# A change to a kernel

A Trainium2 kernel in raw Bass. Each change is traced through the code before it is run; then its result is given, and at the end why.

## The inputs

From the reference program:

~~~python
kernel_name = 'mk_vit_tower_cls_d4_tok_img1024_r4_e944b1'
~~~

The reference program's inputs, by name, type and shape:

~~~text
x: float32 [8, 256, 256, 1]
cls_tok: float32 [1, 1, 256]
L0_tok_Wa: float32 [1024, 1]
L0_tok_ba: float32 [1]
L0_tok_Wd1: float32 [3072, 3]
L0_tok_bd1: float32 [3]
L0_tok_Wd2: float32 [12288, 3]
L0_tok_bd2: float32 [3]
L0_tok_Wd3: float32 [49152, 3]
L0_tok_bd3: float32 [3]
L0_attn_Wk: float32 [64, 256]
L0_attn_Wv: float32 [64, 256]
L0_attn_Wq: float32 [64, 256]
L0_attn_Wg: float32 [1, 256]
L0_attn_bg: float32 [1]
L0_attn_Wo: float32 [256, 64]
L0_ffn_norm_scale: float32 [256]
L0_ffn_w_router: float32 [8, 256]
L0_ffn_w_up: float32 [8, 1024, 256]
L0_ffn_w_down: float32 [8, 256, 512]
L1_attn_Wq_down: float32 [256, 1024]
L1_attn_Wk_down: float32 [256, 1024]
L1_attn_Wv_down: float32 [256, 1024]
L1_attn_Wq_up_c: float32 [64, 8]
L1_attn_Wq_up_e: float32 [64, 8]
L1_attn_Wk_up_c: float32 [64, 8]
L1_attn_Wk_up_e: float32 [64, 8]
L1_attn_Wv_up: float32 [64, 16]
L1_attn_Wc: float32 [256, 256]
L1_ffn_w_router: float32 [16, 256]
L1_ffn_gate_up_proj: float32 [16, 256, 1024]
L1_ffn_down_proj: float32 [16, 512, 256]
L1_ffn_w_gate: float32 [512, 256]
L1_ffn_w_up: float32 [512, 256]
L1_ffn_w_down: float32 [256, 512]
L2_attn_Win_f: float32 [1024, 256]
L2_attn_convw_f: float32 [512, 4]
L2_attn_convb_f: float32 [512]
L2_attn_Wx_f: float32 [80, 512]
L2_attn_Wdt_f: float32 [512, 16]
L2_attn_bdt_f: float32 [512]
L2_attn_Alog_f: float32 [512, 32]
L2_attn_Dp_f: float32 [512]
L2_attn_Wout_f: float32 [256, 512]
L2_attn_ln_g_f: float32 [256]
L2_attn_ln_b_f: float32 [256]
L2_attn_Win_b: float32 [1024, 256]
L2_attn_convw_b: float32 [512, 4]
L2_attn_convb_b: float32 [512]
L2_attn_Wx_b: float32 [80, 512]
L2_attn_Wdt_b: float32 [512, 16]
L2_attn_bdt_b: float32 [512]
L2_attn_Alog_b: float32 [512, 32]
L2_attn_Dp_b: float32 [512]
L2_attn_Wout_b: float32 [256, 512]
L2_attn_ln_g_b: float32 [256]
L2_attn_ln_b_b: float32 [256]
L2_attn_Wfuse: float32 [256, 512]
L2_attn_bfuse: float32 [256]
L2_ffn_gate_w: float32 [8, 256]
L2_ffn_down_w: float32 [8, 64, 256]
L2_ffn_down_b: float32 [8, 64]
L2_ffn_up_w: float32 [8, 256, 64]
L2_ffn_up_b: float32 [8, 256]
L3_attn_W_Q: float32 [256, 256]
L3_attn_W_K: float32 [256, 256]
L3_attn_W_V: float32 [256, 256]
L3_attn_W_K_prime: float32 [256, 256]
L3_attn_W_O: float32 [256, 256]
L3_attn_alpha: float32 []
L3_ffn_router_w: float32 [32, 256]
L3_ffn_router_b: float32 [32]
L3_ffn_weights1: float32 [32, 256, 64]
L3_ffn_bias1: float32 [32, 64]
L3_ffn_weights2: float32 [32, 64, 256]
L3_ffn_bias2: float32 [32, 256]
~~~

## The kernel

This version passes the check below. Parts that the changes do not touch are left out, as marked.

~~~python
from contextlib import ExitStack
import numpy as np
import concourse.bass as bass
from concourse import mybir
F32 = mybir.dt.float32
BF16 = mybir.dt.bfloat16
U32 = mybir.dt.uint32
ALU = mybir.AluOpType
ACT = mybir.ActivationFunctionType
AX = mybir.AxisListType.X
P = 128
B = 8
# ... lines 13 to 19 left out
class Turn:
    def __init__(self, i, per, credit=0):
        self.i, self.per, self.credit = i, per, credit
    def __call__(self, n):
        return self.i * self.per + (n + self.credit)
# ... lines 25 to 39 left out
def settle(eng, k):
    eng.sem_inc(k.passed, 1)
# ... lines 42 to 49 left out
def section_constants(nc, k, cls_tok):
    with nc.Block() as block:
# ... lines 52 to 56 left out
        def _(dve):
# ... lines 58 to 62 left out
            nc.vector.memset(k.ident[:], 0.0).then_inc(k.const_set, 1)
# ... lines 64 to 69 left out
def section_tokens(nc, k, img, wa, wd, tok_b):
# ... lines 71 to 74 left out
    with ExitStack() as ctx:
        sb = lambda name, shape: ctx.enter_context(nc.sbuf_tensor("tok_" + name, shape, F32))
# ... lines 77 to 97 left out
        with nc.Block() as block:
            @block.sync
            def _(sp):
                sp.dma_start(pix[:], img).then_inc(img_in, 16)
                for g in range(4):
                    for l in (1, 2, 3):
                        sp.dma_start(w[l][G * g:G * g + G], wd[l]).then_inc(w_in, 16)
                    sp.dma_start(wca[G * g:G * g + G], wa).then_inc(w_in, 16)
                sp.dma_start(bias[:], tok_b.partition_broadcast(P)).then_inc(w_in, 16)
# ... lines 107 to 122 left out
            def _(dve):
# ... lines 124 to 133 left out
                for l in (1, 2, 3):
                    R, N = cols[l], rows[l]
                    L, Hh = lo[:, :, 0:R, 0:2 * N], hi[:, :, 0:R, 0:2 * N]
# ... lines 137 to 149 left out
                dve.wait_ge(w_in, 16 * 17)
# ... lines 151 to 188 left out
                for l in (3, 2, 1):
                    R, N = cols[l], rows[l]
# ... lines 191 to 199 left out
                    for bb in range(BB):
                        L, Hh = lo[:, bb, 0:R, 0:2 * N], hi[:, bb, 0:R, 0:2 * N]
# ... lines 202 to 209 left out
def layer_norm(nc, k, block, after=None):
# ... lines 211 to 235 left out
    def scalar(act):
# ... lines 237 to 242 left out
        def root(i):
# ... lines 244 to 248 left out
            nc.scalar.activation(rstd[:], rstd[:], ACT.Exp, scale=-0.5).then_inc(k.ln_std, 1)
# ... lines 250 to 254 left out
    def vector(dve, use=None):
# ... lines 256 to 261 left out
        dve.sem_inc(k.ln_free, 1)
# ... lines 263 to 271 left out
def section_memory(nc, k, wqv, wk, wg, bg, wo):
# ... lines 273 to 276 left out
    with ExitStack() as ctx:
        sb = lambda name, shape: ctx.enter_context(nc.sbuf_tensor("mem_" + name, shape, F32))
# ... lines 279 to 295 left out
        with nc.Block() as block:
            @block.sync
            def _(sp):
                for dst, src in ((w_g[:], wg), (nbg[:], bg.partition_broadcast(P)), (w_qv[:], wqv), (w_k[:], wk), (w_o[:], wo)):
                    sp.dma_start(dst, src).then_inc(s["w_in"], 16)
# ... lines 301 to 310 left out
            def _(pe):
                def gate_row(i):
                    if i == 0:
                        pe.wait_ge(s["w_ready"], 1)
# ... lines 315 to 368 left out
                pe.wait_ge(s["w_in"], 16 * 5)
# ... lines 370 to 382 left out
            def _(act):
                def take_qv(i):
# ... lines 385 to 388 left out
                    nc.scalar.copy(v_t[:, i % 2, :], p_qv[M:2 * M, i % 2, 0:T]).then_inc(s["qv_out"], 1)
                def take_keys(i):
# ... lines 391 to 394 left out
                    nc.scalar.copy(keys[0:1, i % 2, 2, :], p_k[0:1, 2 * M:3 * M]).then_inc(s["keys_out"], 1)
# ... lines 396 to 404 left out
                act.wait_ge(s["w_ready"], 1)
                act.wait_ge(s["z_done"], 1)
                nc.scalar.activation(gate[:], p_z[0:B, 0:T], ACT.Exp, bias=nbg[0:B, :], scale=-1.0).then_inc(s["exp_gate"], 1)
# ... lines 408 to 419 left out
            def _(dve):
# ... lines 421 to 438 left out
                dve.wait_ge(s["w_in"], 16 * 5)
                nc.vector.tensor_copy(w_gd[:, :, 0:B * B:B + 1], w_g[:].unsqueeze(2).broadcast_to([P, C, B]))
                nc.vector.tensor_scalar_mul(nbg[:], nbg[:], -1.0).then_inc(s["w_ready"], 1)
# ... lines 442 to 501 left out
def section_attention(nc, k, tag, causal, scale, con, w_q, w_k, w_v, w_o, fold=None, rope=None, w_k2=None, alpha=None):
# ... lines 503 to 506 left out
    with ExitStack() as ctx:
        sb = lambda name, shape, dt=F32: ctx.enter_context(nc.sbuf_tensor(tag + "_" + name, shape, dt))
# ... lines 509 to 553 left out
        with nc.Block() as block:
            @block.sync
            def _(sp):
                ld = lambda dst, src: sp.dma_start(dst, src).then_inc(s["w_in"], 16)
# ... lines 558 to 613 left out
            def _(pe):
# ... lines 615 to 625 left out
                pe.wait_ge(s["w_in"], 16 * n_in)
# ... lines 627 to 758 left out
                def last_out(i):
# ... lines 760 to 808 left out
            def _(act):
# ... lines 810 to 834 left out
                def take_values(u, a):
# ... lines 836 to 839 left out
                    nc.scalar.copy(os_[:, u % 2, a, :], po[:, ua % 2, 0:256]).then_inc(s["os_in"], 1)
# ... lines 841 to 879 left out
            def _(dve):
# ... lines 881 to 890 left out
                dve.wait_ge(s["w_in"], 16 * n_in)
# ... lines 892 to 922 left out
                def row_maxima(u, a, jp):
# ... lines 924 to 934 left out
                    if causal and jp:
                        read_out(dve, "s1", u, a, jp)
                        dve.sem_inc(s["mp_in"], 1)
                def with_last_key(u):
# ... lines 939 to 947 left out
                    dve.sem_inc(s["mp_in"], 1)
# ... lines 949 to 964 left out
                def last_query_max(i):
                    done(dve, "lq", i)
                    link(nc.vector.tensor_reduce(mlq[:], bank("lq", i)[0:HEADS, 0:A, 0:T], AX, ALU.max))
                    nc.vector.tensor_scalar(nlq[:, i % 2, :], mlq[:], -scale, None, ALU.mult).then_inc(s["nlq_in"], 1)
# ... lines 969 to 978 left out
                def take_turned(i):
                    done(dve, "lt", i)
                    src = bank("lt", i)[:, 0, 0:3 * HEADS].rearrange("p (t h) -> p t h", t=3)
                    nc.vector.tensor_copy(pt_[:, 0:2, :], src[:, 0:2, :])
                    released(nc.vector.tensor_copy(pt_[0:1, 2, :], src[0:1, 2, :]), "lt", i)
# ... lines 984 to 993 left out
                for u in range(-2, U + 2):
# ... lines 995 to 1009 left out
                    if 0 <= u < U and g == 3:
                        take_turned(i)
# ... lines 1012 to 1019 left out
DI, NS_, RK, KC = 512, 32, 16, 4
DJ = DI // P
NQ_ = 8
QN = NS_ // NQ_
# ... lines 1024 to 1029 stand in the diff
        ps = lambda name, shape: ctx.enter_context(nc.psum_tensor("ssm_" + name, shape, F32))
        w_in, w_x = sb("win", [P, C, 2 * DI]), sb("wx", [P, DJ, 2 * NS_ + RK])
        w_dt = sb("wdt", [2 * NS_ + RK, DI])
# ... lines 1033 to 1035 left out
        a_n = sb("an", [P, 2, DJ, NS_])
        lnc = sb("lnc", [P, 2, 3, C])
        eye3 = sb("eye3", [3 * NS_, NS_])
        uc2, zs2, dt2, dtu2 = (sb(n, [P, 2, DJ, T]) for n in ("uc", "zs", "dt", "dtu"))
        part = sb("part", [2 * NS_, 2, T], BF16)
        bst2, cst2 = sb("bst", [3 * NS_, 2, T], BF16), sb("cst", [3 * NS_, 2, T], BF16)
        rank = sb("rank", [2 * NS_ + RK, T])
        cb = sb("cb", [P, NS_, L])
        eyeb = sb("eyeb", [3 * NS_, NS_], BF16)
        da = sb("da", [P, 2, NQ_, L])
        hs = sb("hs", [P, 2, NQ_, L])
        hc = sb("hc", [P, 2, NQ_, L])
        bc_l = sb("bcl", [P, 2, 2, NS_])
# ... lines 1049 to 1059 stand in the diff
        ln_tensor, ln_scalar, ln_vector = layer_norm(nc, k, None)
        NCH = DJ * QN
# ... lines 1062 to 1067 stand in the diff
            body(0, 0, 0, None, 0)
            with eng.Fori(0, B // 2 - 1) as m:
                body(2 * m + 1, 1, 0, 0, 0)
# ... lines 1071 to 1085 left out
        with nc.Block() as block:
            @block.sync
            def _(sp):
                f, b = dirs
                first = ((w_in[:], f["win"]), (cols[:, 0], f["cols"]), (w_x[:], f["wx"]), (w_dt[2 * NS_:], f["wdt"]), (a_n[:, 0], f["alog"]),
                         (a_n[:, 1], b["alog"]), (cols[:, 1], b["cols"]), (w_out[:, 0], f["wout"]), (w_out[:, 1], b["wout"]), (w_fu[:], f["wfu"]), (lnc[:, 0, 0:2], f["ln"]),
                         (lnc[:, 1, 0:2], b["ln"]), (lnc[:, 0, 2], bfuse), (eye3[:], con["sel"]))
                for n, (dst, src) in enumerate(first):
# ... lines 1094 to 1099 stand in the diff
                sp.wait_ge(s["f_done"], B)
                sp.dma_start(w_fu[:], b["wfu"]).then_inc(s["out_back"], 16)
            @block.gpsimd
            def _(pool):
                pool.wait_ge(k.ln_free, B + 1)
                pool.sem_inc(s["hc_done"], 4)
                def take(u, d):
                    dst = k.xb[:, :, 0:T] if d == 0 else k.xb[:, :, T - 1::-1]
                    nc.gpsimd.tensor_copy(dst, k.x[:, :, bass.ds(image(u, d), 1), :].rearrange("p c o t -> p c (o t)")).then_inc(s["x_in"], 1)
                def lead(v):
                    nc.gpsimd.memset(e2[:, :, 0:3], 0.0)
                    nc.gpsimd.memset(dt2[:, v, :, 0:2], 0.0)
                    nc.gpsimd.memset(dtu2[:, v, :, 0:1], 0.0).then_inc(s["lead"], 1)
                def taps(u, v, pair):
                    link = per_unit(pool, s["conv_link"], u * 2 + pair, KC - 1)
                    pool.wait_ge(s["proj_free"], Turn(u, 8, 2)(2 * pair + 2))
                    j = slice(2 * pair, 2 * pair + 2)
                    for src in (e2[:, j], dt2[:, v, j], dtu2[:, v, j]):
                        link(nc.gpsimd.tensor_tensor(e1[:, j], e1[:, j], src, ALU.add))
                def cut(u, m):
                    pool.wait_ge(s["part_set"], 2 * u + m + 1)
                    r = slice(0, 2 * NS_)
                    nc.gpsimd.tensor_tensor(rank[r, :], rank[r, :], part[:, m, :], ALU.subtract).then_inc(s["part_cut"], 1)
# ... lines 1123 to 1129 left out
                def soften(u, v, lo, hi, at):
                    w, js = hi - lo, slice(lo, hi)
                    link = soft_link(u, at)
                    pool.wait_ge(s["soft_top"], Turn(u, DJ)(hi))
# ... lines 1134 to 1136 left out
                    nc.gpsimd.tensor_tensor(dtu2[:, v, js], dt2[:, v, js], uc2[:, v, js], ALU.mult).then_inc(s["dt_set"], w)
# ... lines 1138 to 1144 left out
                def last_rate(u, v, d):
                    nc.gpsimd.tensor_tensor(da_l[:], a_n[:, d], dt2[:, v, :, L:T].broadcast_to([P, DJ, NS_]), ALU.mult).then_inc(s["rate_l"], 1)
                def last_token(u, v, d):
# ... lines 1148 to 1151 left out
                    pool.wait_ge(s["decay_l"], u + 1)
# ... lines 1153 to 1155 left out
                    nc.gpsimd.tensor_tensor(t_l[:], t_l[:], over_j(bc_l[:, v, 1]), ALU.mult).then_inc(s["sum_l"], 1)
                def last_gate(u, v):
                    pool.wait_ge(s["y_last"], u + 1)
# ... lines 1159 to 1162 left out
                    nc.gpsimd.tensor_tensor(zs2[:, v, :, L], zs2[:, v, :, L], y_l[:, 0, :], ALU.mult).then_inc(s["z_last"], 1)
                def body(u, v, d, before, after):
                    scanned, summed, c_free = Turn(u, SUB, 4), Turn(u, NCH, 2), Turn(u, NS_, 2)
                    for n in range(NCH):
# ... lines 1167 to 1186 left out
                        if after is not None:
                            if n == 1:
                                take(u + 1, after)
                            if n == 2:
                                pool.wait_ge(s["dt_set"], Turn(u, DJ)(DJ))
# ... lines 1192 to 1216 left out
            def _(pe):
                ln_tensor(pe)
                pe.wait_ge(s["w_first"], 16 * 2)
                def project(u, n):
                    pe.wait_ge(s["proj_free"], Turn(u, 8, 2)(n - 1))
                    for c in range(C):
                        ins = nc.tensor.matmul(pm[:, n % 2, 0:T], w_in[:, c, n * P:n * P + P], k.xb[:, c, 0:T], start=(c == 0), stop=(c == C - 1))
                    ins.then_inc(s["proj_done"], 1)
                def b_c_rank(u, v):
                    pe.wait_ge(s["proj_free"], Turn(u, 8, 2)(8))
                    pe.wait_ge(s["uc_done"], u + 1)
# ... lines 1228 to 1236 stand in the diff
                    nc.tensor.matmul(pm[:, int(j == 1), 0:T], w_dt[r, j * P:j * P + P], rank[r, :], start=True, stop=True).then_inc(s["dt_done"], 1)
                def spread_c(u, v, n):
                    pe.wait_ge(s["c_free"], Turn(u, NS_, 2)(n - 1))
                    nc.tensor.matmul(pm[:, n % 2, 0:L], one_state(n), cst2[:, v, 0:L], start=True, stop=True).then_inc(s["c_done"], 1)
                def spread_last(u, v):
                    pe.wait_ge(s["stacked"], u + 1)
                    for m, src in enumerate((bst2, cst2)):
                        ins = nc.tensor.matmul(pm[:, 0, m * NS_:m * NS_ + NS_], src[:, v, L:T].broadcast_to([3 * NS_, P]), eyeb[:], start=True, stop=True)
# ... lines 1245 to 1250 stand in the diff
                    ins.then_inc(s["b_done"], 1)
                def total(u, v, d, n, m):
                    j, q = n // QN, n % QN
                    if m % 2 == 0:
# ... lines 1255 to 1260 stand in the diff
                        st = 2 * m + o
                        ins = nc.tensor.matmul(py[:, j % 2, 0:L], k.ident[:], hc[:, n % 2, st, :], start=False, stop=(q == QN - 1 and st == NQ_ - 1))
                    if m == 3:
                        ins.then_inc(s["y_free"], 1)
                def outward(u, v, d, m):
                    if m == 0:
                        pe.wait_ge(s["ys_done"], Turn(u, DJ, 2)(DJ))
                        pe.wait_ge(s["z_last"], u + 1)
                    c = m // 2
                    for j in (2 * (m % 2), 2 * (m % 2) + 1):
                        ins = nc.tensor.matmul(pm[:, c, 0:T], w_out[:, d, j, c * P:c * P + P], zs2[:, v, j, :], start=(j == 0), stop=(j == DJ - 1))
                    if m == 3:
                        ins.then_inc(s["o_done"], 1)
                def variance(u):
                    pe.wait_ge(s["sqd"], u + 1)
                    for c in range(C):
                        ins = nc.tensor.matmul(pm[:, 1, 0:T], k.mean[:], k.ln_sq[:, c, :], start=(c == 0), stop=(c == C - 1))
                    ins.then_inc(s["var"], 1)
                def fuse(u, c):
                    pe.wait_ge(s["normed"], u + 1)
                    for cc in range(C):
                        ins = nc.tensor.matmul(pm[:, c, 0:T], w_fu[:, cc, c * P:c * P + P], k.ln_cen[:, cc, :], start=(cc == 0), stop=(cc == C - 1))
                    if c == 0:
                        ins.then_inc(s["f_done"], 1)
                def body(u, v, d, before, after):
                    if before is not None:
                        pe.wait_ge(s["f_out"], u + 1)
                    pe.wait_ge(s["dt_free"], Turn(u, DJ)(DJ))
                    pe.wait_ge(s["last_out"], u + 1)
                    for n in range(NCH):
                        for m in range(4):
                            if 4 * n + m + 2 < SUB:
                                spread_b(u, v, 4 * n + m + 2)
                            elif after is not None:
                                spread_b(u + 1, 1 - v, 4 * n + m + 2 - SUB)
                            if n >= 2:
# ... lines 1297 to 1302 stand in the diff
                            if after is not None:
                                if (n, m) == (4, 0):
                                    if (after, d) == (1, 0):
                                        pe.wait_ge(s["in_back"], 16 * 3)
                                    pe.wait_ge(s["x_in"], u + 2)
                                    pe.wait_ge(s["c_free"], Turn(u, NS_, 2)(NS_))
# ... lines 1309 to 1312 left out
                                        pe.wait_ge(s["o_out"], u)
                                    project(u + 1, 3 + m)
                                if (n, m) in ((8, 0), (8, 1)):
# ... lines 1316 to 1321 stand in the diff
                                    time_step(u + 1, n - 9)
                                if (n, m) == (14, 2):
                                    if before is not None:
                                        pe.wait_ge(s["f_out"], u + 2)
                                    spread_last(u + 1, 1 - v)
                            if before is not None:
                                if n == 6:
                                    if m == 0:
                                        if after is not None:
                                            pe.wait_ge(s["proj_free"], Turn(u + 1, 8, 2)(DJ))
                                        else:
                                            pe.wait_ge(s["c_free"], Turn(u, NS_, 2)(NS_))
                                    outward(u - 1, 1 - v, before, m)
                                if (n, m) == (11, 1):
                                    if after is not None:
                                        pe.wait_ge(s["dt_free"], Turn(u + 1, DJ)(2))
# ... lines 1338 to 1340 left out
                                if (n, m) == (13, 0):
                                    if after is not None:
                                        pe.wait_ge(s["dt_free"], Turn(u + 1, DJ)(DJ))
                                    fuse(u - 1, 0)
                    if (before, d) == (0, 1):
                        pe.wait_ge(s["out_back"], 16)
                pe.wait_ge(s["x_in"], 1)
                for n in range(8):
# ... lines 1349 to 1354 stand in the diff
                spread_last(0, 0)
                for p in range(2):
                    spread_b(0, 0, p)
                pe.wait_ge(s["w_ready"], 2)
# ... lines 1359 to 1370 left out
            def _(act):
                ln_scalar(act)
                link = Link(act, k.act_link)
# ... lines 1374 to 1379 stand in the diff
                    act.wait_ge(s["proj_done"], Turn(u, 8)(n + 1))
                    for m, dst in enumerate((e2[:, n, 3:T], dt2[:, v, n, 2:T], dtu2[:, v, n, 1:T])):
                        nc.scalar.activation(dst, pm[:, n % 2, 0:T - (KC - 1 - m)], ACT.Copy, scale=cols[:, d, n, m:m + 1])
                    nc.scalar.activation(e1[:, n, :], pm[:, n % 2, 0:T], ACT.Identity, bias=cols[:, d, n, KC:KC + 1], scale=cols[:, d, n, KC - 1:KC]).then_inc(s["proj_free"], 1)
                def take_z(u, v):
                    for n in range(DJ):
                        act.wait_ge(s["proj_done"], Turn(u, 8)(DJ + n + 1))
                        nc.scalar.activation(zs2[:, v, n, :], pm[:, n % 2, 0:T], ACT.Silu).then_inc(s["proj_free"], 1)
                    act.wait_ge(s["conv_link"], Turn(u, 2 * (KC - 1))(2 * (KC - 1)))
                    nc.scalar.activation(uc2[:, v], e1[:], ACT.Silu).then_inc(s["uc_done"], 1)
                    act.preload_act_table_set("natural_log_exp_and_others")
                def take_rank(u):
                    act.wait_ge(s["xd_done"], u + 1)
# ... lines 1393 to 1398 stand in the diff
                def stack(u, v):
                    act.wait_ge(s["part_cut"], 2 * u + 2)
                    for m, src in enumerate((part[:, 0], part[:, 1], rank)):
                        at = slice(m * NS_, m * NS_ + NS_)
                        nc.scalar.copy(bst2[at, v, :], src[0:NS_, :])
                        ins = nc.scalar.copy(cst2[at, v, :], src[NS_:2 * NS_, :])
                    ins.then_inc(s["stacked"], 1)
                def take_dt(u, v, d, j):
                    act.wait_ge(s["dt_done"], Turn(u, DJ)(j + 1))
                    src = pm[:, int(j == 1), 0:T]
                    nc.scalar.activation(dt2[:, v, j, :], src, ACT.Relu, bias=cols[:, d, j, KC + 1:KC + 2])
                    nc.scalar.activation(e1[:, j, :], src, ACT.Abs, bias=cols[:, d, j, KC + 1:KC + 2]).then_inc(s["dt_free"], 1)
                def soften(u, v):
                    hlink = per_unit(act, s["act_head"], u, 2)
                    act.wait_ge(s["dt_free"], Turn(u, DJ)(DJ))
                    hlink(nc.scalar.activation(e1[:], e1[:], ACT.Exp, scale=-1.0))
                    nc.scalar.activation(dtu2[:, v], e1[:], ACT.Identity, bias=k.ones[:, 0:1], scale=-0.5)
                    hlink(nc.scalar.activation(e2[:], e1[:], ACT.Ln, bias=k.ones[:, 0:1]))
                    act.sem_inc(s["dt_exp"], 1)
                def soft_top(u, lo, hi):
                    act.wait_ge(s["soft_low"], Turn(u, DJ)(hi))
                    nc.scalar.activation(e1[:, lo:hi], e1[:, lo:hi], ACT.Relu).then_inc(s["soft_top"], hi - lo)
                def take_out(u):
                    act.wait_ge(s["o_done"], u + 1)
                    nc.scalar.copy(k.ln_cen[:], pm[:, :, 0:T]).then_inc(s["o_out"], 1)
# ... lines 1424 to 1426 left out
                def root(u):
                    act.wait_ge(s["var"], u + 1)
                    per_unit(act, s["act_tail"], u, 1)(nc.scalar.activation(k.ln_rstd[:], pm[:, 1, 0:T], ACT.Ln, bias=k.eps[:, 0:1]))
                    nc.scalar.activation(pm[:, 1, 0:T], k.ln_rstd[:], ACT.Exp, scale=-0.5).then_inc(s["std"], 1)
                def affine(u, d):
                    act.wait_ge(s["scaled"], u + 1)
                    for c in range(C):
                        ins = nc.scalar.activation(k.ln_cen[:, c, :], k.ln_cen[:, c, :], ACT.Identity, bias=lnc[:, d, 1, c:c + 1], scale=lnc[:, d, 0, c:c + 1])
                    ins.then_inc(s["normed"], 1)
                def decay(u, v, d, n, m, free):
                    j, q = n // QN, n % QN
                    if q == 0 and m == 0:
                        act.wait_ge(s["dt_set"], Turn(u, DJ)(j + 1))
                    if free is not None:
                        act.wait_ge(s["b_free"], free)
                    for o in range(2):
                        st = q * NQ_ + 2 * m + o
                        ins = nc.scalar.activation(da[:, n % 2, 2 * m + o, 1:L], dt2[:, v, j, 1:L], ACT.Exp, scale=a_n[:, d, j, st:st + 1])
                    ins.then_inc(s["da_done"], 1)
                def take_last(u, v):
                    act.wait_ge(s["last_bc"], u + 1)
                    nc.scalar.copy(bc_l[:, v], pm[:, 0, 0:2 * NS_].rearrange("p (m n) -> p m n", m=2)).then_inc(s["last_out"], 1)
                def decay_last(u):
                    act.wait_ge(s["rate_l"], u + 1)
                    nc.scalar.activation(da_l[:], da_l[:], ACT.Exp).then_inc(s["decay_l"], 1)
                def body(u, v, d, before, after):
                    for n in range(NCH):
                        if n == 6 and after is not None:
                            take_u(u + 1, 1 - v, after, 3)
                        if n == 7 and before is not None:
                            take_out(u - 1)
                        if n == 9 and before is not None:
                            square(u - 1)
                        if n == 11 and before is not None:
                            root(u - 1)
# ... lines 1462 to 1467 stand in the diff
                            elif after is not None:
                                decay(u + 1, 1 - v, after, 0, m, free)
                            if n < QN:
                                for o in range(2):
# ... lines 1472 to 1477 stand in the diff
                            if n == 4:
                                take_u(u + 1, 1 - v, after, 0)
                            if n == 5:
                                take_u(u + 1, 1 - v, after, 1)
                                take_u(u + 1, 1 - v, after, 2)
                            if n == 7:
# ... lines 1484 to 1489 stand in the diff
                                second(u + 1)
                            if n == 11:
                                take_dt(u + 1, 1 - v, after, 2)
                            if n == 12:
                                take_dt(u + 1, 1 - v, after, 3)
                                soften(u + 1, 1 - v)
                            if n == 13:
                                stack(u + 1, 1 - v)
# ... lines 1498 to 1503 stand in the diff
                act.wait_ge(s["rates"], 1)
# ... lines 1505 to 1510 stand in the diff
                second(0)
                soften(0, 0)
                soft_top(0, 0, 1)
                stack(0, 0)
                soft_top(0, 1, 4)
                take_last(0, 0)
# ... lines 1517 to 1522 stand in the diff
                take_out(last)
                square(last)
# ... lines 1525 to 1527 left out
            def _(dve):
# ... lines 1529 to 1532 left out
                dve.wait_ge(s["w_first"], 16 * 2)
                dve.wait_ge(s["w_in"], 16 * 12)
                nc.vector.tensor_scalar_min(a_n[:], a_n[:], 83.0).then_inc(s["rates"], 1)
                nc.vector.tensor_copy(eyeb[:], eye3[:]).then_inc(s["eye_set"], 1)
                link(nc.vector.tensor_reduce(w_mid[:], w_out[:], AX, ALU.add))
                link(nc.vector.tensor_scalar_mul(w_mid[:], w_mid[:], 1.0 / D))
                nc.vector.tensor_tensor(w_out[:], w_out[:], w_mid[:].unsqueeze(3).broadcast_to([P, 2, DJ, D]), ALU.subtract).then_inc(s["w_ready"], 1)
                for dd in range(2):
                    for j in range(DJ):
                        ins = nc.vector.tensor_scalar(skip[:, dd, j, :], k.ident[:], cols[:, dd, j, KC + 2:KC + 3], None, ALU.mult)
                ins.then_inc(s["w_ready"], 1)
                dve.sem_inc(s["b_free"], 4)
                dve.sem_inc(s["y_free"], 2)
                dve.sem_inc(s["ys_done"], 2)
                dve.sem_inc(s["f_out"], 2)
                def out_chunk(u, v, d, j):
                    dve.wait_ge(s["y_free"], Turn(u, NCH, 2)((j + 1) * QN))
                    nc.vector.tensor_tensor(zs2[:, v, j, 0:L], zs2[:, v, j, 0:L], py[:, j % 2, 0:L], ALU.mult).then_inc(s["ys_done"], 1)
                def out_last(u):
                    dve.wait_ge(s["sum_l"], u + 1)
                    nc.vector.tensor_reduce(y_l[:, 0, :], t_l[:], AX, ALU.add).then_inc(s["y_last"], 1)
                def scale(u):
                    dve.wait_ge(s["std"], u + 1)
                    nc.vector.tensor_tensor(k.ln_cen[:], k.ln_cen[:], pm[:, 1, 0:T].unsqueeze(1).broadcast_to([P, C, T]), ALU.mult).then_inc(s["scaled"], 1)
                def add(u, d):
                    dve.wait_ge(s["f_done"], u + 1)
                    for c in range(C):
                        hb = k.h[:, c, bass.ds(image(u, d), 1), :].rearrange("p o t -> p (o t)")
                        if d == 0:
                            ins = nc.vector.scalar_tensor_tensor(out=hb, in0=pm[:, c, 0:T], scalar=lnc[:, 0, 2, c:c + 1], in1=hb, op0=ALU.add, op1=ALU.add)
                        else:
# ... lines 1564 to 1569 stand in the diff
                    b2 = pb[:, p % 4]
                    dve.wait_ge(s["b_done"], Turn(u, SUB)(p + 1))
                    nc.vector.tensor_tensor(b2, b2, dtu2[:, v, j:j + 1, 0:L].broadcast_to([P, 2, L]), ALU.mult).then_inc(s["b_set"], 1)
                def body(u, v, d, before, after):
                    for n in range(NCH):
                        q = n % QN
                        j = n // QN
                        for m in range(4):
                            p = 4 * n + m
                            if p + 1 < SUB:
                                product(u, v, p + 1)
                            elif after is not None:
                                product(u + 1, 1 - v, 0)
# ... lines 1583 to 1589 stand in the diff
                                out_chunk(u, v, d, j - 1)
                            if before is not None:
                                if (n, m) == (2, 0):
# ... lines 1593 to 1595 left out
                                if (n, m) == (11, 2):
                                    scale(u - 1)
# ... lines 1598 to 1604 left out
                scale(last)
                add(last, 1)
        clear(nc, k, s.values())
def section_adapters(nc, k, w_g, w_d, b_d, w_u, b_u):
    E, BN = 8, 64
    HC = E * BN // P
    with ExitStack() as ctx:
        sb = lambda name, shape, dt=F32: ctx.enter_context(nc.sbuf_tensor("ada_" + name, shape, dt))
# ... lines 1613 to 1618 left out
        st = sb("st", [B, 4])
        mx, ix, fx = sb("mx", [B, 8]), sb("ix", [B, 8], U32), sb("fx", [B, 2])
        hot = sb("hot", [B, 2, E])
        diag = sb("diag", [B, B, E])
# ... lines 1623 to 1627 left out
        py = k.ln_ps
        s = {n: signal(nc, ctx, "ada_" + n) for n in "w_in pooled logits sm_in sm_out diag_set spread gates_set h_done h_act h_scaled y_done y_out".split()}
        ln_tensor, ln_scalar, ln_vector = layer_norm(nc, k, None)
        with nc.Block() as block:
            @block.sync
            def _(sp):
                for dst, src in ((wg[:], w_g), (wd[:], w_d), (wu[:], w_u), (bd[:], b_d), (bu[:], b_u), (iota[:], k.iota[0:E].partition_broadcast(P))):
                    sp.dma_start(dst, src).then_inc(s["w_in"], 16)
            @block.tensor
            def _(pe):
# ... lines 1638 to 1654 left out
                pe.wait_ge(s["w_in"], 16 * 6)
# ... lines 1656 to 1661 left out
                pe.wait_ge(s["diag_set"], 1)
                nc.tensor.matmul(pl[:, 0:B * E], k.ones[0:B, 0:P], diag[:].rearrange("p b e -> p (b e)"), start=True, stop=True).then_inc(s["spread"], 1)
# ... lines 1664 to 1669 left out
            def _(act):
# ... lines 1671 to 1673 left out
                act.wait_ge(s["w_in"], 16 * 6)
# ... lines 1675 to 1684 left out
            def _(dve):
# ... lines 1686 to 1690 left out
                def scale(i):
# ... lines 1692 to 1704 left out
                nc.vector.tensor_scalar(lg[:], pl[0:B, 0:E], st[:, 0:1], None, ALU.subtract).then_inc(s["sm_in"], 1)
                dve.wait_ge(s["w_in"], 16 * 6)
# ... lines 1707 to 1721 left out
                nc.vector.tensor_tensor(diag[:], wt[:].unsqueeze(1).broadcast_to([B, B, E]), k.ident[0:B, 0:B].unsqueeze(2).broadcast_to([B, B, E]), ALU.mult).then_inc(s["diag_set"], 1)
# ... lines 1723 to 1739 left out
NCK = -(-NTOK // P)
# ... lines 1741 to 1743 left out
NCK = -(-NTOK // P)
def chunk_width(m):
    return min(P, NTOK - m * P)
def section_sparse(nc, k, tag, E, top, w_router, w_up, w_down, b_router=None, scale=None, shared=False):
# ... lines 1748 to 1756 left out
    with ExitStack() as ctx:
        sb = lambda name, shape, dt=F32: ctx.enter_context(nc.sbuf_tensor(tag + "_" + name, shape, dt))
# ... lines 1759 to 1769 left out
        mx, st, gt = sb("mx", [P, 2, NCK]), sb("st", [P, NCK]), sb("gt", [P, 3, NCK])
# ... lines 1771 to 1820 left out
        with nc.Block() as block:
            @block.sync
            def _(sp):
# ... lines 1824 to 1826 left out
                if rms:
                    sp.dma_start(sc[:], scale).then_inc(s["r_in"], 16)
# ... lines 1829 to 2023 left out
            def _(act):
# ... lines 2025 to 2030 left out
                def root(i):
# ... lines 2032 to 2038 left out
                    nc.scalar.activation(rstd[:, i % 2], rstd[:, i % 2], ACT.Exp, scale=-0.5).then_inc(s["std"], 1)
                def take_tokens(i):
                    for m in chunks_of[i]:
                        w = chunk_width(m)
                        act.wait_ge(s["turned"], m + 1)
                        nc.scalar.copy(tok[0:w, m, :], pl[0:w, m % 2, 0:2 * E + D]).then_inc(s["tok_out"], 1)
# ... lines 2045 to 2056 left out
                if top == "sigmoid1":
                    act.wait_ge(s["gate_set"], 1)
                    act.wait_ge(s["tok_out"], NCK)
                    for m in range(NCK):
                        w = chunk_width(m)
                        nc.scalar.activation(tok[0:w, m, rows], tok[0:w, m, rows], ACT.Copy, scale=gt[0:w, 0, m:m + 1]).then_inc(s["tok_set"], 1)
                else:
                    act.wait_ge(s["tok_out"], NCK)
                    act.sem_inc(s["tok_set"], NCK)
# ... lines 2066 to 2071 left out
                def take_rows(b):
# ... lines 2073 to 2075 left out
                    nc.scalar.copy(xt[:, b % 2].rearrange("p c t -> p (c t)"), px(b)[:, 0:D]).then_inc(s["xt_in"], 1)
# ... lines 2077 to 2087 left out
                def take_result(b):
# ... lines 2089 to 2091 left out
                    nc.scalar.activation(yo[:, b % YR, :], pl[:, 1, 0:D], ACT.Copy if glu else ACT.Relu).then_inc(s["y_in"], 1)
# ... lines 2093 to 2260 left out
def build(nc, a, out, last):
    with ExitStack() as ctx:
        sb = lambda name, shape, dt=F32: ctx.enter_context(nc.sbuf_tensor(name, shape, dt))
# ... lines 2264 to 2276 left out
        k.ident = sb("ident", [P, P])
# ... lines 2278 to 2280 left out
        k.ln_ps = ctx.enter_context(nc.psum_tensor("ln_ps", [P, 2, BANK], F32))
# ... lines 2282 to 2312 left out
def kmajors(w):
    E, K, M = w.shape
# ... lines 2315 to 2423 left out
~~~

## The check

Each version is built for the chip and then run in the instruction-level simulator with its race detector on. The run must end, and the outputs must be finite and agree with the reference within bounds. A version can fail by a data race, a semaphore race, a deadlock, NaN or inf, wrong values, a read of memory that it has not written, or a refusal by the build. The simulator fills memory that was never written with NaN and refuses most reads of bytes that still belong to an earlier tile.

## Change 1, to the kernel above

~~~diff
--- before.py
+++ after.py
@@ -1024,6 +1024,7 @@
 TU = T + KC - 1
 def section_mamba(nc, k, con, dirs, bfuse):
     UN = 2 * B
+    NT = 4
     L = T - 1
     with ExitStack() as ctx:
         sb = lambda name, shape, dt=F32: ctx.enter_context(nc.sbuf_tensor("ssm_" + name, shape, dt))
@@ -1049,11 +1050,12 @@
         h_l = sb("hl", [P, 2, DJ, NS_])
         da_l, t_l = sb("dal", [P, DJ, NS_]), sb("tl", [P, DJ, NS_])
         y_l = sb("yl", [P, 2, DJ])
+        diag, b_t, dtu_t = sb("diag", [P, 2, 2, NT, P]), sb("bt", [P, 2, NT]), sb("dtut", [P, 2, 2, P])
         e1, e2 = sb("e1", [P, DJ, T]), sb("e2", [P, DJ, T])
         pb = ps("pb", [P, 4, 2, L])
         py = ps("py", [P, 2, BANK])
         pm = k.ln_ps
-        names = ("w_first w_in w_ready eye_set rates in_back out_back x_in proj_done proj_free lead uc_done xd_done xd_out part_set part_cut stacked last_bc last_out rate_l decay_l sum_l y_last z_last dt_done "
+        names = ("bt_done bt_out tr_done tr_out diag_set w_first w_in w_ready eye_set rates in_back out_back x_in proj_done proj_free lead uc_done xd_done xd_out part_set part_cut stacked last_bc last_out rate_l decay_l sum_l y_last z_last dt_done "
                  "dt_free dt_exp dt_set c_done c_free b_done b_free da_done b_set hc_done y_free ys_done o_done o_out "
                  "sqd var std scaled normed f_done f_out conv_link soft_link soft_low soft_top last_link act_head act_tail").split()
         s = {n: signal(nc, ctx, "ssm_" + n) for n in names}
@@ -1062,6 +1064,11 @@
         SUB = 4 * NCH
         def image(u, d):
             return u - B * d
+        def on_tensor(p):
+            return p % (4 * QN) >= 4 * QN - NT // 2
+        def on_vector(p):
+            return sum(1 for x in range(p + 1) if not on_tensor(x))
+        NV = on_vector(SUB - 1)
         def one_state(n):
             return eyeb[:, n:n + 1].broadcast_to([3 * NS_, P])
         def units(eng, body):
@@ -1094,6 +1101,7 @@
                     sp.dma_start(dst, src).then_inc(s["w_first" if n < 2 else "w_in"], 16)
                 sp.wait_ge(s["proj_done"], 8 * B)
                 sp.wait_ge(s["xd_done"], B)
+                sp.wait_ge(s["bt_done"], B)
                 sp.wait_ge(s["dt_done"], DJ * B)
                 for dst, src in ((w_in[:], b["win"]), (w_x[:], b["wx"]), (w_dt[2 * NS_:], b["wdt"])):
                     sp.dma_start(dst, src).then_inc(s["in_back"], 16)
@@ -1228,9 +1236,22 @@
                     for j in range(DJ):
                         ins = nc.tensor.matmul(pm[0:2 * NS_ + RK, 0, 0:T], w_x[:, j, :], uc2[:, v, j, :], start=(j == 0), stop=(j == DJ - 1))
                     ins.then_inc(s["xd_done"], 1)
+                def b_columns(u, v):
+                    for h in range(2):
+                        for j in range(DJ):
+                            ins = nc.tensor.matmul(pm[:, 1, h * NT:h * NT + NT], uc2[:, v, j, h * P:h * P + P], w_x[:, j, NS_ - NT:NS_], start=(j == 0), stop=(j == DJ - 1))
+                    ins.then_inc(s["bt_done"], 1)
+                def turn_dtu(u, v, j):
+                    pe.wait_ge(s["ys_done"], Turn(u, DJ, 2)(j))
+                    pe.wait_ge(s["dt_set"], Turn(u, DJ)(j + 1))
+                    for h in range(2):
+                        ins = nc.tensor.transpose(py[:, (j + 1) % 2, h * P:h * P + P], dtu2[:, v, j, h * P:h * P + P], k.ident[:])
+                    ins.then_inc(s["tr_done"], 1)
                 def time_step(u, j):
                     if j == 0:
                         pe.wait_ge(s["xd_out"], u + 1)
+                    if j == 1:
+                        pe.wait_ge(s["bt_out"], u + 1)
                     r = slice(2 * NS_, 2 * NS_ + RK)
                     if j >= 2:
                         pe.wait_ge(s["dt_free"], Turn(u, DJ)(j if j == 3 else 1))
@@ -1245,6 +1266,15 @@
                     ins.then_inc(s["last_bc"], 1)
                 def spread_b(u, v, p):
                     pe.wait_ge(s["b_free"], Turn(u, SUB, 4)(p - 3))
+                    if on_tensor(p):
+                        j, st = p // (NS_ // 2), 2 * (p % (NS_ // 2)) - (NS_ - NT)
+                        if st == 0:
+                            pe.wait_ge(s["tr_out"], Turn(u, DJ, 1)(j + 1))
+                            pe.wait_ge(s["diag_set"], u + 1)
+                        for h in range(2):
+                            ins = nc.tensor.matmul(pb[:, p % 4, :, h * P:h * P + P], dtu_t[:, j % 2, h, :], diag[:, v, h, st:st + 2, :], start=True, stop=True)
+                        ins.then_inc(s["b_done"], 1)
+                        return
                     for o in range(2):
                         st = 2 * (p % (NS_ // 2)) + o
                         ins = nc.tensor.matmul(pb[:, p % 4, o, :], one_state(st), bst2[:, v, 0:L], start=True, stop=True)
@@ -1255,6 +1285,7 @@
                         pe.wait_ge(s["hc_done"], Turn(u, 2 * NCH, 4)(2 * n + m // 2 + 1))
                     if m == 0 and q == 0:
                         pe.wait_ge(s["ys_done"], Turn(u, DJ, 2)(j - 1))
+                        pe.wait_ge(s["tr_out"], Turn(u, DJ, 1)(j))
                     if m == 0 and q == 0:
                         nc.tensor.matmul(py[:, j % 2, 0:L], skip[:, d, j, :], uc2[:, v, j, 0:L], start=True, stop=False)
                     for o in range(2):
@@ -1297,6 +1328,8 @@
                                 total(u, v, d, n - 2, m)
                             elif before is not None:
                                 total(u - 1, 1 - v, before, NCH - 2 + n, m)
+                            if n % QN == 2 and m == 2:
+                                turn_dtu(u, v, n // QN)
                             if n < QN:
                                 spread_c(u, v, NQ_ * n + 2 * m)
                                 spread_c(u, v, NQ_ * n + 2 * m + 1)
@@ -1316,6 +1349,7 @@
                                     project(u + 1, 6 + m)
                                 if (n, m) == (9, 0):
                                     b_c_rank(u + 1, 1 - v)
+                                    b_columns(u + 1, 1 - v)
                                 if n == 10 and m < 2:
                                     time_step(u + 1, m)
                                 if (n, m) in ((11, 0), (12, 0)):
@@ -1349,6 +1383,7 @@
                     project(0, n)
                 pe.wait_ge(s["w_in"], 16 * 12)
                 b_c_rank(0, 0)
+                b_columns(0, 0)
                 for j in range(DJ):
                     time_step(0, j)
                 pe.wait_ge(s["eye_set"], 1)
@@ -1374,6 +1409,7 @@
                 act.wait_ge(s["w_first"], 16 * 2)
                 act.sem_inc(s["proj_free"], 2)
                 act.sem_inc(s["c_free"], 2)
+                act.sem_inc(s["tr_out"], 1)
                 def take_u(u, v, d, n):
                     if n == 0:
                         act.wait_ge(s["lead"], u + 1)
@@ -1393,6 +1429,22 @@
                     nc.scalar.copy(rank[:], pm[0:2 * NS_ + RK, 0, 0:T]).then_inc(s["xd_out"], 1)
                     act.wait_ge(s["xd_out"], u + 1)
                     nc.scalar.copy(part[:, 0, :], rank[0:2 * NS_, :]).then_inc(s["part_set"], 1)
+                def take_columns(u):
+                    act.wait_ge(s["bt_done"], u + 1)
+                    nc.scalar.copy(b_t[:].rearrange("p h n -> p (h n)"), pm[:, 1, 0:2 * NT]).then_inc(s["bt_out"], 1)
+                def build_diag(u, v, h):
+                    if h == 0:
+                        act.wait_ge(s["bt_out"], u + 1)
+                    for st in range(NT):
+                        ins = nc.scalar.activation(diag[:, v, h, st, :], k.ident[:], ACT.Copy, scale=b_t[:, h, st:st + 1])
+                    if h == 1:
+                        ins.then_inc(s["diag_set"], 1)
+                def take_turned(u, v, j):
+                    used = Turn(u, SUB)(4 * QN * (j - 1))
+                    if not isinstance(u, int) or used > 0:
+                        act.wait_ge(s["b_done"], used)
+                    act.wait_ge(s["tr_done"], Turn(u, DJ)(j + 1))
+                    nc.scalar.copy(dtu_t[:, j % 2], py[:, (j + 1) % 2, 0:L].rearrange("p (h t) -> p h t", h=2)).then_inc(s["tr_out"], 1)
                 def second(u):
                     act.wait_ge(s["part_cut"], 2 * u + 1)
                     nc.scalar.copy(part[:, 1, :], rank[0:2 * NS_, :]).then_inc(s["part_set"], 1)
@@ -1462,6 +1514,8 @@
                         if n == 12 and before is not None:
                             affine(u - 1, before)
                         for m in range(4):
+                            if n == QN - 1 and m == 0:
+                                take_turned(u, v, 0)
                             free = Turn(u, SUB, 4)(4 * (n - 1) + m + 1) if n or before is not None else None
                             if n + 1 < NCH:
                                 decay(u, v, d, n + 1, m, free)
@@ -1472,6 +1526,8 @@
                                     st = NQ_ * n + 2 * m + o
                                     act.wait_ge(s["c_done"], Turn(u, NS_)(st + 1))
                                     nc.scalar.copy(cb[:, st, :], pm[:, st % 2, 0:L]).then_inc(s["c_free"], 1)
+                            if n % QN == QN - 1 and n > QN and m == 1:
+                                take_turned(u, v, n // QN)
                         if n == 1 and before is not None:
                             decay_last(u - 1)
                         if after is not None:
@@ -1484,6 +1540,7 @@
                                 take_z(u + 1, 1 - v)
                             if n == 9:
                                 take_rank(u + 1)
+                                take_columns(u + 1)
                             if n == 10:
                                 take_dt(u + 1, 1 - v, after, 0)
                                 take_dt(u + 1, 1 - v, after, 1)
@@ -1498,6 +1555,10 @@
                             if n == 14:
                                 soft_top(u + 1, 0, 4)
                                 take_last(u + 1, 1 - v)
+                            if n in (14, 15):
+                                if n == 14:
+                                    act.wait_ge(s["b_done"], Turn(u, SUB)(1))
+                                build_diag(u + 1, 1 - v, n - 14)
                 for n in range(DJ):
                     take_u(0, 0, 0, n)
                 take_z(0, 0)
@@ -1505,6 +1566,7 @@
                 link(nc.scalar.activation(a_n[:], a_n[:], ACT.Exp))
                 nc.scalar.mul(a_n[:], a_n[:], -1.0).then_inc(s["rates"], 1)
                 take_rank(0)
+                take_columns(0)
                 act.wait_ge(s["w_in"], 16 * 12)
                 for j in range(DJ):
                     take_dt(0, 0, 0, j)
@@ -1517,6 +1579,8 @@
                 act.wait_ge(s["rates"], 2)
                 for m in range(4):
                     decay(0, 0, 0, 0, m, None)
+                for h in range(2):
+                    build_diag(0, 0, h)
                 units(act, body)
                 last = UN - 1
                 decay_last(last)
@@ -1564,6 +1628,8 @@
                             ins = nc.vector.tensor_tensor(hb, hb, pm[:, c, T - 1::-1], ALU.add)
                     ins.then_inc(s["f_out"], 1)
                 def product(u, v, p):
+                    if on_tensor(p):
+                        return
                     j = p // (4 * QN)
                     if p % (4 * QN) == 0:
                         dve.wait_ge(s["dt_set"], Turn(u, DJ)(j + 1))
@@ -1583,7 +1649,10 @@
                             if m % 2 == 0:
                                 dve.wait_ge(s["hc_done"], Turn(u, 2 * NCH, 4)(2 * n + m // 2 - 3))
                             dve.wait_ge(s["da_done"], Turn(u, SUB)(p + 1))
-                            dve.wait_ge(s["b_set"], Turn(u, SUB)(p + 1))
+                            if on_tensor(p):
+                                dve.wait_ge(s["b_done"], Turn(u, SUB)(p + 1))
+                            else:
+                                dve.wait_ge(s["b_set"], Turn(u, NV)(on_vector(p)))
                             two = lambda ap: ap.rearrange("p s t -> p (s t)")
                             nc.vector.tensor_tensor_scan(two(hs[:, n % 2, 2 * m:2 * m + 2, :]), two(da[:, n % 2, 2 * m:2 * m + 2, :]), two(pb[:, p % 4]), 0.0, ALU.mult, ALU.add).then_inc(s["b_free"], 1)
                             if m == 0 and q == 2 and j:
~~~

### Trace

1. Hunks in order.
- New constant `NT = 4`. SBUF adds `diag`, `b_t`, `dtu_t`: 8 KiB + 32 B + 2 KiB per partition. Five semaphores are added: bt_done, bt_out, tr_done, tr_out, diag_set.
- `on_tensor`, `on_vector`, `NV` split the 64 sub-steps.
- SP adds a wait on `bt_done` before refilling `w_x`.
- PE: `b_columns` (pm bank 1), `turn_dtu` (py bank (j+1)%2), a `bt_out` wait in `time_step`, a new branch in `spread_b` (pb bank p%4), a `tr_out` wait in `total`, and three call sites.
- ACT: a credit of 1 on `tr_out`, `take_columns`, `build_diag`, `take_turned`, and their call sites in the body and prologue.
- DVE: `product` returns early on tensor steps; the scan waits on `b_done` or on a recounted `b_set`.

2. Numbers. The halves `h*P` cover L = 256, so T = 257. NCH = 16, SUB = 64, QN = 4. `p % 16 >= 14` selects p = 14, 15, 30, 31, 46, 47, 62, 63, so NV = 56. For p = 14, 15, `st` is 0, 2, meaning states 28 to 31, which match columns `NS_ - NT:NS_` of `w_x`.

3. Is the new arithmetic right? `dtu_t` is [time, channel] and `diag` is [time, state, time'] with B on the diagonal, so `lhsT.T @ rhs` gives dtu[t', ch]·B[t', state]. That is what `product` made by multiplying `b2` with `dtu2`. The two h matmuls share one bank and both have start=True. The Trainium skill's PSUM page says that the flag clears written bits and not data, and neither half accumulates afterwards. Values agree.

4. Can `b_columns` overwrite live data in pm bank 1? `b_c_rank`, just before it, waits `proj_free` at 8u+10, meaning all eight projections of the unit are released. The next bank-1 writer shown, `time_step` j = 1, gains `pe.wait_ge(s["bt_out"], u + 1)`. Closed by that line. The refill of `w_x` waits `bt_done` ≥ B.

5. `diag` has a slot per v. `build_diag(u+1, 1-v)` waits `b_done` ≥ 64u+1, past every `spread_b` matmul of unit u-1, the previous reader of that slot. `b_t` is read after `bt_out` ≥ u+1. The pointer scale with Copy is the form `take_u` also uses, on a [P, 1] fp32 operand. The prologue builds unit 0's slot before the first body.

6. `dtu_t` slot j%2: `used` = 64u + 16(j-1). For j = 2 in unit 1 that is 80, exactly after p = 15 of that unit, the last reader of slot 0. For j = 0 it is 48, after p = 47 of unit 0. For unit 0 the values -16 and 0 skip the wait, with no earlier reader. Safe.

7. py: `turn_dtu` j goes into the bank of chunk j-1 after `ys_done` ≥ 4u+j+2, which is out_chunk(j-1) finished. `total` for chunk j+1 reuses that bank only after `tr_out` ≥ 4u+j+2, which is take_turned(j). For unit 0, chunk 0 needs 1, which is the credit. No overlap there.

8. DVE counts: p = 13 needs `b_set` 14, p = 16 needs 15, and p = 14, 15 wait `b_done` 15, 16. `b_done` still rises once per p in both branches. These agree.

9. What remains is whether the new waits form a cycle. PE issues `spread_b` for p = 4n+m+2 as the first thing in trip (n, m). So p = 14, 30, 46, 62 come at (3,0), (7,0), (11,0), (15,0), each waiting `tr_out` ≥ 4u+j+2, meaning take_turned(u, j). ACT runs take_turned at (3, m=0), and then at n = 7, 11, 15 with m = 1. Everything ACT waits for before those points must come from PE trips before (3,0), (7,0), (11,0), (15,0) respectively.

10. j = 0: ACT before (3,0) needs `c_done` for states up to 23, issued by PE at (2,3), and `tr_done` 4u+1 from (2,2). Satisfied before PE blocks.

11. j = 1: ACT's n = 7 starts with `take_out(u - 1)`, needing `o_done` from `outward` m = 3 at PE (6,3). Decays m = 0, 1 need scans 24 and 25, whose `spread_b` are long issued. `tr_done` comes from (6,2). This one also resolves.

12. j = 2: ACT's n = 11 starts, ahead of the m loop, with
`if n == 11 and before is not None:` / `root(u - 1)`,
and `root` begins with `act.wait_ge(s["var"], u + 1)`; called with u-1 it needs `var` ≥ u. The increment comes from `variance(u - 1)` on PE. Where is that call? Its line is left out. It must be under `before is not None`, since the last unit has after = None, as does its root. The printed part of that block holds n == 6 (outward), then `if (n, m) == (11, 1):` with a `dt_free` wait, then three unseen lines, then (13, 0) with fuse. The unseen lines follow the (11, 1) test, so `variance` is likely not issued before PE trip (11, 1).

13. Run unit u = 1, the first with `before` set. PE at (11,0) calls `spread_b(1, v, 46)`: 46 % 16 = 14, j = 2, st = 0, so it waits `tr_out` ≥ 4·1 + 1 + 3 = 8. Increments so far: credit 1, unit 0's four, and unit 1's j = 0 and j = 1, total 7. The eighth is `take_turned(1, v, 2)`, at ACT (11, m = 1).

14. ACT stands at `root(0)`, waiting `var` ≥ 1. `var` is 0, because `variance(0)` lies behind PE's blocked wait. Does another increment rescue either side? `tr_out` is raised only by ACT's credit and by `take_turned`; `var` only inside `variance`. Could PE pass its wait? The skill's TensorE page lets LDWEIGHTS be pulled ahead of in-flight matmuls, but matmuls keep program order, so variance cannot overtake. Could ACT reach m = 1 first? `root` stands before `for m in range(4)` on the same in-order queue. The cycle is closed: PE (11,0) → ACT (11,1) → ACT root → PE (11,1).

15. Does unit 0 escape? Yes: `before` is None, so root is skipped and unit 0 runs through. j = 3 at n = 15 has no such head call on ACT, so only j = 2 is affected.

16. Remaining places: operand kinds are legal (PE writes PSUM, ACT reads PSUM and SBUF; no GpSimd PSUM access). The SBUF total cannot be formed from the printed lines; growth is about 10 KiB.

17. Weighing: arithmetic, slots and counts hold, and no race was found. The one fault is certain on every schedule, since it follows from program order on two queues: from unit 1, trip n = 11, PE and ACT should wait on each other for ever. A refusal for space is possible but unsupported. The forecast is a deadlock.

Verdict before the run: it deadlocks (chance of passing: 4 in 100).

### Result

The version deadlocked.

~~~text
DeadlockException: Deadlock detected!
simulate(): machine quiescent with 9 timeline(s) still parked — deadlock:
  Core 0: PE waits for ACT, ACT waits for PE.
  The program has branches, so an instruction said to be still to come may never run.
  Core 0: PE is stuck at I-15289 (EventSemaphore, just before kernel.py:1275): ssm_tr_out (Sem135) is 7 and must be >= 8. ACT I-20084 (TensorCopy, kernel.py:1447) adds 1 on each pass of its loop, and ACT is stuck in that loop at I-20373; 27 more instructions would add to it.
  Core 0: ACT is stuck at I-20373 (Activation, kernel.py:1481): ssm_var (Sem166) is 0 and must be >= 1. PE I-15313 (Matmult, kernel.py:1308) would add 1, but comes 15 instructions after I-15289, where PE is stuck; 7 more instructions would add to it.
  Core 0: SP is stuck at I-11664 (EventSemaphore, just before kernel.py:1107): ssm_proj_done (Sem125) is 24 and must be >= 64. PE I-14993 (Matmult, kernel.py:1231) adds 1 on each pass of its loop, and PE is stuck in that loop at I-15289; 47 more instructions would add to it.
  Core 0: PL is stuck at I-12212 (EventSemaphore, just before kernel.py:1186): ssm_y_free (Sem171) is 27 and must be >= 28. PE I-14761 (Matmult, kernel.py:1293) adds 1 on each pass of its loop, and PE is stuck in that loop at I
~~~

## Trying a fix

Step 14 closes this cycle, with steps 12 and 13: PE at trip (11, 0) is I-15289, `ssm_tr_out` 7 against 8; ACT at `root` is I-20373, `ssm_var` 0 against 1. A repair has to put `take_turned(u, v, 2)` ahead of `root(u - 1)` on ACT.

~~~diff
--- before.py
+++ after.py
@@ -1510,4 +1510,6 @@
                         if n == 9 and before is not None:
                             square(u - 1)
+                        if n % QN == QN - 1:
+                            take_turned(u, v, n // QN)
                         if n == 11 and before is not None:
                             root(u - 1)
@@ -1515,6 +1517,4 @@
                             affine(u - 1, before)
                         for m in range(4):
-                            if n == QN - 1 and m == 0:
-                                take_turned(u, v, 0)
                             free = Turn(u, SUB, 4)(4 * (n - 1) + m + 1) if n or before is not None else None
                             if n + 1 < NCH:
@@ -1527,6 +1527,4 @@
                                     act.wait_ge(s["c_done"], Turn(u, NS_)(st + 1))
                                     nc.scalar.copy(cb[:, st, :], pm[:, st % 2, 0:L]).then_inc(s["c_free"], 1)
-                            if n % QN == QN - 1 and n > QN and m == 1:
-                                take_turned(u, v, n // QN)
                         if n == 1 and before is not None:
                             decay_last(u - 1)
~~~

At n = 11 the copy now needs only `tr_done` from PE (10, 2), behind DVE's out_chunk at (10, 0), whose decays ACT issued at n = 9. It then frees PE to reach `variance`. The copies at n = 7 and 15 move earlier but wait only on PE (6, 2) and (14, 2); n = 3 keeps its order. No count or space changes. The risk is a later race or deadlock that unit 1's stop hid, in left-out lines. Chance of passing: 85 in 100.

The patched version passed the check.

The run confirms that the patched version passes; it was not run on a chip. The patch cures the fault and keeps the change. "needs only `tr_done`" is false: `act.wait_ge(s["b_done"], used)` also stands there, met since p = 15. "wait only" is false in the same way: at n = 7 that wait is met since p = 63 of the unit before (unit 0 skips it), and at n = 15 since p = 31. "A repair has to" is too strong: issuing `variance(u - 1)` on PE ahead of the wait at (11, 0) would also break this cycle; that was not run. Hoisting at those two trips is more than the cycle asks, and no run tested it alone. Given up: two groups of decays ahead of the copy at n = 7, 11 and 15.

## Why change 1 failed

The rule comes from the code's issue order: no wait on one in-order queue may need, directly or through other queues, an increment that stands behind a wait on the first queue's own later increments. Before the change `spread_b` waited only for `b_free`; for p = 46 that asks for scans up to 42, whose decays ACT issues at n = 9, before `root`. A chip would hang too (not run): the hang page names unsatisfiable semaphore waits as a cause.

The trace in hindsight. Steps 12 to 14 decided it, and by the real cause. Step 12 rested on left-out lines for the place of `variance`; the message settles that by naming an increment that comes after PE's blocked wait. Step 15 holds for unit 0: `proj_done` of 24 means three units projected, so PE had run unit 1's body past the projection for unit 2. The space total that step 16 left open is settled as far as the build goes, since the program ran to the deadlock. Step 17's finding that arithmetic, slots and counts hold is borne out by the patched version, which keeps them and passes.

To carry over. When a change makes one in-order queue wait for a new step on another, list every wait that the other queue meets before that step, and check that none needs, directly or through a third queue, an increment the first queue issues after its own new wait; do this for a later unit too, where calls guarded by `before is not None` become active.
